# A change to a kernel

A Trainium2 kernel in raw Bass. Each change is traced through the code before it is run; then its result is given, and at the end why.

## The inputs

The reference program's inputs, by name, type and shape:

~~~text
x: float32 [1024, 128]
src: int32 [32768]
dst: int32 [32768]
edge_attr_64: float32 [32768, 64]
L0_gnn_mW1: float32 [320, 256]
L0_gnn_mb1: float32 [256]
L0_gnn_mW2: float32 [256, 256]
L0_gnn_mb2: float32 [256]
L0_gnn_mW3: float32 [256, 128]
L0_gnn_mb3: float32 [128]
L0_gnn_uW1: float32 [384, 256]
L0_gnn_ub1: float32 [256]
L0_gnn_uW2: float32 [256, 256]
L0_gnn_ub2: float32 [256]
L0_gnn_uW3: float32 [256, 128]
L0_gnn_ub3: float32 [128]
L1_gnn_W: float32 [128, 128]
L1_gnn_b: float32 [128]
~~~

## The kernel

This version passes the check below. Parts that the changes do not touch are left out, as marked.

~~~python
from contextlib import ExitStack
import concourse.bass as bass
from concourse import mybir
P = 128
ALU = mybir.AluOpType
ACT = mybir.ActivationFunctionType
F32 = mybir.dt.float32
F32R = mybir.dt.float32r
BF16 = mybir.dt.bfloat16
F16 = mybir.dt.float16
# ... lines 11 to 17 stand in the diff
    ED = edge_attr_t.shape[0]
    H = mW2.shape[0]
    NC = N // P
    KH = H // P
    GT = 4
    GE = GT * P
    GROUPS = TILES // GT
    HB = 512
    NH = N // HB
    HC = NC // NH
    halves_by_m = [(n, m) for n in range(NH) for m in range(KH)]
    VT = 10
    NW = 32
    WD = N // NW
    WK = WD * NC
    KR, KN, KP = 3, 86, 88
    MORE = NW * -(-TILES // VT)
# ... lines 35 to 43 stand in the diff
        def sem(name):
            return ctx.enter_context(nc.semaphore(name))
        bank = [ctx.enter_context(nc.psum_tensor(f"bank{i}", [P, HB], F32)) for i in range(8)]
        acc_bank = bank[0:2]
        z1t_bank = bank[4:6]
        z2_bank = [bank[3], bank[6]]
        msg_bank = bank[7]
        tab_bank = [bank[2], bank[3], bank[0], bank[1]]
# ... lines 52 to 56 left out
        agg_bank = bank[0:4]
# ... lines 58 to 67 stand in the diff
        u1_sb = sb("u1_sb", [P, 3, H])
# ... lines 69 to 76 left out
        ident = sb("ident", [P, P])
# ... lines 78 to 93 stand in the diff
        low_f = sb("low_f", [P, TILES + PAD])
        key_f = sb("key_f", [P, TILES + PAD])
# ... lines 96 to 101 stand in the diff
        back_iota = sb("back_iota", [NW, TILES])
        node_0 = sb("node_0", [NW, 1])
        upto = sb("upto", [NW, NW])
        end_mm = sb("end_mm", [P, 2, 2])
# ... lines 106 to 115 left out
        ct_sb = sb("ct_sb", [P, NC, N])
# ... lines 117 to 121 left out
        deg_in = sb("deg_in", [P, NC])
# ... lines 123 to 128 stand in the diff
        m_hi = sb("m_hi", [P, 2, GT, D], F32R)
        m_lo = sb("m_lo", [P, 2, GT, D], F32R)
        inc = sb("inc", [P, GT, N], F32R)
# ... lines 132 to 134 left out
        w1_hi, w1_lo = inc[:, 1, 0:2 * H], inc[:, 1, 2 * H:4 * H]
# ... lines 136 to 143 stand in the diff
        tail_sb = oh_key[:, :, :, :, :].rearrange("p h t r n -> p (h t r n)").bitcast(F32)
        y_sb = tail_sb[:, 0:N].rearrange("p (c d) -> p c d", c=NC)
        o_sb = tail_sb[:, N:2 * N].rearrange("p (c d) -> p c d", c=NC)
        splits = [
# ... lines 148 to 153 stand in the diff
        ld_idx = sem("ld_idx")
        ld_w1 = sem("ld_w1")
        ld_w = sem("ld_w")
        consts_pool = sem("consts_pool")
# ... lines 158 to 165 left out
        w_hi_ready = sem("w_hi_ready")
        w_lo_ready = sem("w_lo_ready")
        xb_ready = sem("xb_ready")
# ... lines 169 to 177 stand in the diff
        ends_turned = sem("ends_turned")
# ... lines 179 to 193 left out
        into_ready = sem("into_ready")
# ... lines 195 to 203 stand in the diff
        h1_lo_ready = sem("h1_lo_ready")
        z2_psum = sem("z2_psum")
# ... lines 206 to 209 left out
        dist_ready = sem("dist_ready")
        inc_ready = sem("inc_ready")
        scattered = sem("scattered")
# ... lines 213 to 230 left out
        out_ready = sem("out_ready")
# ... lines 232 to 238 stand in the diff
        LAST_W = 2 * (NW - 2) + 1
# ... lines 240 to 243 left out
        FIRST = -2
# ... lines 245 to 251 stand in the diff
        @block.sync
        def _(sp):
            sp.dma_start(x_sb[:, :, :], x.rearrange("(c p) d -> p c d", p=P)).then_inc(ld_x, 16)
# ... lines 255 to 262 stand in the diff
                (ub1_sb[:, :], ub1_cols),
# ... lines 264 to 274 left out
            for to, frm in loads:
                sp.dma_start(to, frm).then_inc(ld_w, 16)
            def load_edges(g, b):
# ... lines 278 to 293 stand in the diff
                sp.dma_start(out[rows, :].rearrange("(c p) d -> p c d", p=P),
                             o_sb[:, 2 * pair:2 * pair + 2, :]).then_inc(stored, 16)
            sp.wait_ge(stored, 16 * NC // 2)
        @block.gpsimd
        def _(pool):
            steps = [0]
            def step(ins):
                steps[0] += 1
                ins.then_inc(pool_step, 1)
                pool.wait_ge(pool_step, steps[0])
            nc.gpsimd.iota(iota_f[:, :], pattern=[[1, N]], base=0, channel_multiplier=0,
                           allow_small_or_imprecise_dtypes=True).then_inc(consts_pool, 1)
            nc.gpsimd.iota(minus_base[:, :], pattern=[[-WK, NW]], base=0, channel_multiplier=0,
                           allow_small_or_imprecise_dtypes=True).then_inc(consts_pool, 1)
# ... lines 308 to 313 stand in the diff
            nc.gpsimd.affine_select(out=upto[:, :], in_=upto[:, :], compare_op=ALU.is_ge, fill=0.0,
                                    base=0, pattern=[[1, NW]], channel_multiplier=-1).then_inc(consts_pool, 1)
            step(nc.gpsimd.memset(ident[:, :], 0.0))
            nc.gpsimd.affine_select(out=ident[:, :], in_=ident[:, :], compare_op=ALU.not_equal, fill=1.0,
# ... lines 318 to 358 stand in the diff
                    mm = nc.tensor.transpose(bank[4][:, half * P:(half + 1) * P], dst_f[:, half * P:(half + 1) * P], ident[:, :])
                mm.then_inc(ends_turned, 1)
            def spread_ends():
# ... lines 362 to 369 stand in the diff
            def turn_starts():
# ... lines 371 to 410 left out
            def update_of_node(k):
# ... lines 412 to 418 stand in the diff
                pairs = [x.rearrange("p (b a n) -> p b a n", a=2, n=PAIR_ATT)
# ... lines 420 to 424 left out
                for w, x in ((u_node_hi, 1), (u_node_lo, 1), (u_node_hi, 2)):
                    for a in range(2):
                        mm = nc.tensor.matmul(pairs[0][:, :, a, :], w[:, 1, part], pairs[x][:, :, 1 - a, :],
                                              start=False, stop=(w is u_node_hi and x == 2), skip_group_check=True)
# ... lines 429 to 449 stand in the diff
                wait(pe, h2_ready, 2 * g + m - 1)
                parts = [(w, a, k) for w, a in ((w2_hi, h1_hi), (w2_lo, h1_hi), (w2_hi, h1_lo)) for k in range(KH)]
                for n, (w, a, k) in enumerate(parts):
                    mm = nc.tensor.matmul(z2_bank[m][:, :], w[:, k, m * P:(m + 1) * P], a[:, b, k, :],
                                          start=(n == 0), stop=(n == len(parts) - 1))
                mm.then_inc(z2_psum, 1)
            def messages(g):
                pe.wait_ge(h2_ready, 2 * g + 2)
                wait(pe, m_lo_ready, g)
                for t in range(GT):
                    for k in range(KH):
                        mm = nc.tensor.matmul(msg_bank[:, t * D:(t + 1) * D], h2_sb[:, k, t * P:(t + 1) * P],
                                              w3_sb[:, k, :], start=(t == 0 and k == 0), stop=(k == KH - 1),
                                              skip_group_check=True)
                mm.then_inc(m_psum, 1)
            def scatter(g, b, t):
                if t == 0:
                    pe.wait_ge(m_lo_ready, g + 1)
                pe.wait_ge(inc_ready, GT * g + (t + 1))
                for part in (m_hi, m_lo):
                    for n in range(NH):
                        mm = nc.tensor.matmul(acc_bank[n][:, :], part[:, b, t, :], inc[:, t, n * HB:(n + 1) * HB],
                                              start=(is_first(g) and t == 0 and part is m_hi), stop=False,
                                              skip_group_check=True)
                mm.then_inc(scattered, 1)
# ... lines 475 to 504 left out
            def group(g, b, i):
                now, nxt, past = exists(g), exists(g + 1), exists(g - 1)
                if now:
                    second_layer(g, b, 0)
                    second_layer(g, b, 1)
                more = isinstance(g, int) and g == LAST_W + 1
                if more:
                    scatter(g - 1, 1 - b, 0)
# ... lines 513 to 523 stand in the diff
                    window(i + 1)
                if past:
                    scatter(g - 1, 1 - b, 1)
                    scatter(g - 1, 1 - b, 2)
                    scatter(g - 1, 1 - b, 3)
            turn_starts()
# ... lines 530 to 536 stand in the diff
                    pe.wait_ge(sum_ready[n], 1)
                nc.tensor.matmul(u1_bank[n][m][:, :], u1_sb[:, 1, m * P:(m + 1) * P], sum_t[:, n * HB:(n + 1) * HB],
                                 start=True, stop=True).then_inc(u1_psum, 1)
            def update_second(n, m):
                if m == 0:
                    pe.wait_ge(u1_ready, KH * (n + 1))
# ... lines 543 to 589 left out
        def _(act):
# ... lines 591 to 593 left out
            for whole, hi, lo in splits[0:W1_SPLITS]:
                nc.scalar.copy(hi, whole).then_inc(w_hi_ready, 1)
            for n in range(NH):
# ... lines 597 to 612 stand in the diff
                nc.scalar.activation(h1_hi[:, b, k, :], z1t_bank[k][:, :], ACT.Relu).then_inc(h1_hi_ready, 1)
            def relu_second(g, m):
# ... lines 615 to 624 stand in the diff
                nc.scalar.copy(m_hi[:, b, :, :].rearrange("p t d -> p (t d)"), msg_bank[:, :]).then_inc(m_hi_ready, 1)
            def group(g, b, i):
                now, nxt, past = exists(g), exists(g + 1), exists(g - 1)
                if now:
                    relu_second(g, 0)
                if past:
                    distance(g - 1, 2)
                if now:
                    relu_second(g, 1)
                if nxt:
                    relu_first(g + 1, 1 - b, 0)
                if past:
# ... lines 637 to 660 stand in the diff
                act.wait_ge(u1_added, k + 1)
                nc.scalar.activation(uh_sb[:, m, n * HB:(n + 1) * HB], uh_sb[:, m, n * HB:(n + 1) * HB],
                                     ACT.Relu).then_inc(u1_ready, 1)
# ... lines 664 to 678 left out
        def _(dve):
            steps = [0]
            def step(ins):
                steps[0] += 1
                ins.then_inc(dve_step, 1)
            def settle():
                dve.wait_ge(dve_step, steps[0])
            def row_stats(rows, chunks, ready):
# ... lines 687 to 693 left out
                nc.vector.tensor_scalar(root[:, 0, part], mv[:, part, 1], LN_EPS, None, ALU.add).then_inc(ready, 1)
            def normalise(rows, chunks, roots, final):
# ... lines 696 to 698 left out
                for c in chunks:
# ... lines 700 to 706 stand in the diff
# ... lines 707 to 709 left out
            for n in range(NH):
                part = slice(n * HB, (n + 1) * HB)
# ... lines 712 to 717 stand in the diff
# ... lines 718 to 727 left out
# ... lines 728 to 739 stand in the diff
                                               h1_hi[:, b, k, :].bitcast(F32), ALU.max,
                                               ALU.subtract).then_inc(h1_lo_ready, 1)
            def low_messages(g, b):
                dve.wait_ge(m_hi_ready, g + 1)
# ... lines 744 to 753 stand in the diff
                now, nxt, past = exists(g), exists(g + 1), exists(g - 1)
                makes = made_in(i) and not (isinstance(g, int) and g == FIRST)
                if makes:
                    tile0 = window_tile(i + 2)
# ... lines 758 to 765 stand in the diff
                    incidence(g - 1, 2)
                if nxt:
                    low_first(g + 1, 1 - b, 0)
                if past:
                    incidence(g - 1, 3)
                if makes:
# ... lines 772 to 777 stand in the diff
                    incidence(g, 0)
# ... lines 779 to 792 stand in the diff
                nc.vector.tensor_scalar(oh_low[:, slot, j, :], iota_h[:, 0:P], low_f[:, bass.ds(tile, 1)], None, ALU.is_equal)
# ... lines 794 to 837 left out
            def degrees():
# ... lines 839 to 843 left out
                step(nc.vector.tensor_tensor(cnt[:, :], deg_in[:, :], deg_out[:, :], ALU.add))
# ... lines 845 to 852 stand in the diff
            step(nc.vector.scalar_tensor_tensor(in_w[:, 0, :], last, node_0[:, :], in_w[:, 0, :], ALU.is_ge, ALU.mult))
# ... lines 854 to 878 left out
            def middles():
# ... lines 880 to 888 left out
# ... lines 889 to 894 stand in the diff
# ... lines 895 to 913 left out
            for half in range(2):
                part = slice(half * MORE // 2, (half + 1) * MORE // 2)
                nc.vector.tensor_copy(more_i[:, 0, part], bank[4 + half][0:1, 0:MORE // 2])
                rows = nc.vector.scalar_tensor_tensor(more_i[:, 1, part], iota_f[0:1, part], float(VT),
# ... lines 918 to 924 stand in the diff
                dve.wait_ge(u1_psum, k + 1)
                nc.vector.tensor_tensor(uh_sb[:, m, n * HB:(n + 1) * HB], u1_bank[n][m][:, :],
                                        uh_sb[:, m, n * HB:(n + 1) * HB], ALU.add).then_inc(u1_added, 1)
# ... lines 928 to 970 left out
def kernel(**inputs):
# ... lines 972 to 975 left out
    tiles = a["src"].shape[0] // P
    def columns(v, n):
        return np.ascontiguousarray(v.reshape(-1, n).T)
    def row(v):
        return np.ascontiguousarray(v.reshape(1, -1))
    L = "L0_gnn_"
    arrays = {
# ... lines 983 to 988 stand in the diff
# ... lines 989 to 1002 left out
~~~

## The check

Each version is built for the chip and then run in the instruction-level simulator with its race detector on. The run must end, and the outputs must be finite and agree with the reference within bounds. A version can fail by a data race, a semaphore race, a deadlock, NaN or inf, wrong values, a read of memory that it has not written, or a refusal by the build. The simulator fills memory that was never written with NaN and refuses most reads of bytes that still belong to an earlier tile. The race detector takes semaphore waits and drains, with what follows from them, as order. Queue order serves between TensorE's matmuls and transposes, except in the row-tile case below; on another engine it does not order a compute instruction's write after an earlier compute instruction's read, whatever the distance. It also counts as data races, when nothing orders them, two engines on one PSUM bank and 32-partition quadrant, reads included; two matmuls from different row tiles of one tiling mode into one bank and quadrant; and two Pool instructions in which different Q7 cores both read or both write the same 16 partitions, the cores being counted from each operand's start partition. A wait on an engine's compute instruction covers its earlier compute instructions. Most reads of SBUF or PSUM bytes last written under another tensor's name are refused, padding included.

## Change 1, to the kernel above

~~~diff
--- before.py
+++ after.py
@@ -11,7 +11,7 @@
 I32 = mybir.dt.int32
 AX_X = mybir.AxisListType.X
 LN_EPS = 1e-5
-def gnn_preln_kernel(nc, x, src_cols, dst_cols, edge_attr_t, mW1, mb1, mW2, mb2_cols, mW3, mb3,
+def gnn_preln_kernel(nc, x, src_cols, dst_cols, dst_row, edge_attr_t, mW1, mb1, mW2, mb2_cols, mW3, mb3,
                      uW1, ub1_cols, uW2, ub2_cols, uW3, ub3, gcn_W, gcn_b, out):
     N, D = x.shape
     TILES = src_cols.shape[1]
@@ -35,9 +35,14 @@
     PAD = 2 * VT
     HOT = 2
     PAIR_ATT = 32
+    NEAR = 32
+    MAIN = GROUPS - 1
+    RING = 4
+    WINS = 4
     assert D == P and 2 * ED == P and H == 2 * P and GROUPS % 2 == 0
     table_a = nc.dram_tensor("table_a", [N, H], F32).ap()
-    table_b = nc.dram_tensor("table_b", [N, H], F32).ap()
+    table_bh = nc.dram_tensor("table_bh", [N, H], F32).ap()
+    table_bl = nc.dram_tensor("table_bl", [N, H], F32).ap()
     with ExitStack() as ctx:
         def sb(name, shape, dt=F32):
             return ctx.enter_context(nc.sbuf_tensor(name, shape, dt))
@@ -58,10 +63,6 @@
         x_sb = sb("x_sb", [P, NC, D])
         ends_i = sb("ends_i", [P, 2, TILES], I32)
         src_i, dst_i = ends_i[:, 0, :], ends_i[:, 1, :]
-        w1_sb = sb("w1_sb", [P, 2, H])
-        w1e_sb = sb("w1e_sb", [P, H])
-        b1_all = sb("b1_all", [P, H])
-        w2_sb = sb("w2_sb", [P, KH, H])
         b2_sb = sb("b2_sb", [P, KH])
         w3_sb = sb("w3_sb", [P, KH, D])
         b3_all = sb("b3_all", [P, D])
@@ -78,16 +79,17 @@
         ones_col = sb("ones_col", [P, 1])
         w2_hi = sb("w2_hi", [P, KH, H], F32R)
         w2_lo = sb("w2_lo", [P, KH, H], F32R)
-        u_node = sb("u_node", [P, 2, H])
-        u_node_hi = sb("u_node_hi", [P, 2, H], F32R)
-        u_node_lo = sb("u_node_lo", [P, 2, H], F32R)
+        w1e_hi = sb("w1e_hi", [P, H], F32R)
+        near_w = sb("near_w", [P, WINS, H], F32R)
+        near_raw = sb("near_raw", [P, 2, H])
+        w1e_lo = near_w[0:ED, 0, :]
         stats = sb("stats", [P, NC, 6])
         mv = sb("mv", [P, NC, 2])
         root = sb("root", [P, 2, NC])
         inv_root = sb("inv_root", [P, 2, NC])
         rstd, dinv = inv_root[:, 0, :], inv_root[:, 1, :]
         h_sb = sb("h_sb", [P, NC, D])
-        tab_sb = sb("tab_sb", [P, NC, 2, H])
+        tab_all = sb("tab_all", [P, 2 * NC * H])
         uh_sb = sb("uh_sb", [P, KH, N])
         src_f = sb("src_f", [P, TILES])
         dst_f = sb("dst_f", [P, TILES])
@@ -96,6 +98,16 @@
         neg_mid = sb("neg_mid", [P, TILES])
         half_gap = sb("half_gap", [P, TILES])
         times = sb("times", [P, TILES])
+        rest = sb("rest", [P, TILES])
+        base_f = sb("base_f", [P, GROUPS])
+        near_f = sb("near_f", [P, GROUPS])
+        base_i = sb("base_i", [1, GROUPS], I32)
+        lane_i = sb("lane_i", [P, 1], I32)
+        lane_f = sb("lane_f", [P, 1])
+        far_g = sb("far_g", [1, 2, GROUPS])
+        far_t = sb("far_t", [1, TILES])
+        far_i = sb("far_i", [1, 1 + GROUPS], I32)
+        ends_v = sb("ends_v", [P, 2, GT], I32)
         part_i = sb("part_i", [P, 2, TILES], I32)
         part_f = sb("part_f", [P, TILES])
         minus_base = sb("minus_base", [P, NW])
@@ -123,6 +135,9 @@
         cnt = sb("cnt", [P, NC])
         cb3 = sb("cb3", [P, NC, D])
         e_raw = sb("e_raw", [P, 2, GE])
+        e_hl = sb("e_hl", [P, 2, GE], F32R)
+        dst_all = sb("dst_all", [P, 2, GE], I32)
+        near_hot = sb("near_hot", [P, 2, GE], F32R)
         h1_hi = sb("h1_hi", [P, 2, KH, GE], F32R)
         h1_lo = sb("h1_lo", [P, 2, KH, GE], F32R)
         h2_sb = sb("h2_sb", [P, KH, GE])
@@ -136,8 +151,17 @@
         iota_f = ct_sb[:, 0, :]
         xb_sb = x_sb
         h_t = cb3[:, :, :].rearrange("p c d -> p (c d)")
-        tab_all = tab_sb[:, :, :, :].rearrange("p c t n -> p (c t n)")
-        got = tab_all.rearrange("p (b t s n) -> p b t s n", b=2, t=GT, s=2)
+        tab_sb = tab_all[:, 0:NC * H].rearrange("p (c n) -> p c n", c=NC)
+        b_hi = h1_hi[:, :, :, :].rearrange("p b k n -> p (b k n)").rearrange("p (c n) -> p c n", c=NC)
+        b_lo = h1_lo[:, :, :, :].rearrange("p b k n -> p (b k n)").rearrange("p (c n) -> p c n", c=NC)
+        u_node_hi = inc[:, 0, 0:2 * H].rearrange("p (k n) -> p k n", k=2)
+        u_node_lo = inc[:, 0, 2 * H:4 * H].rearrange("p (k n) -> p k n", k=2)
+        w1_sb = ct_sb[:, 1, 0:2 * H].rearrange("p (k n) -> p k n", k=2)
+        w2_sb = ct_sb[:, 1, 2 * H:4 * H].rearrange("p (k n) -> p k n", k=2)
+        w1e_sb = ct_sb[:, 2, 0:H]
+        b1_all = ct_sb[:, 2, H:2 * H]
+        u_node = ct_sb[:, 2, 2 * H:4 * H].rearrange("p (k n) -> p k n", k=2)
+        got = tab_all[:, :].rearrange("p (b t n) -> p b t n", b=RING, t=GT)
         u_a = tab_all[:, 0:KH * N].rearrange("p (k n) -> p k n", k=KH)
         sum_t = tab_all[:, KH * N:KH * N + N]
         x1_sb = tab_all[:, KH * N + N:KH * N + 2 * N].rearrange("p (c d) -> p c d", c=NC)
@@ -148,6 +172,7 @@
             (w1_sb[:, :, :].rearrange("p k n -> p (k n)"), w1_hi, w1_lo),
             (u_node[:, :, :], u_node_hi[:, :, :], u_node_lo[:, :, :]),
             (w2_sb[:, :, :], w2_hi[:, :, :], w2_lo[:, :, :]),
+            (w1e_sb, w1e_hi[:, :], w1e_lo),
         ]
         W1_SPLITS = 1
         ld_x = sem("ld_x")
@@ -169,9 +194,13 @@
         u_node_ready = sem("u_node_ready")
         tab_psum = sem("tab_psum")
         tab_a_ready = sem("tab_a_ready")
-        tab_b_ready = sem("tab_b_ready")
+        ld_b1 = sem("ld_b1")
+        b_hi_ready = sem("b_hi_ready")
+        b_lo_ready = sem("b_lo_ready")
         tab_a_stored = sem("tab_a_stored")
-        tab_b_stored = sem("tab_b_stored")
+        b_stored = sem("b_stored")
+        base_ready = sem("base_ready")
+        far_ready = sem("far_ready")
         uh_psum = sem("uh_psum")
         uh_ready = sem("uh_ready")
         ends_ready = sem("ends_ready")
@@ -195,9 +224,16 @@
         into_psum = sem("into_psum")
         cb3_ready = sem("cb3_ready")
         sums_ready = sem("sums_ready")
-        ga_done = [[sem(f"ga_done{b}_{j}") for j in range(GT)] for b in range(2)]
-        gb_done = [[sem(f"gb_done{b}_{j}") for j in range(GT)] for b in range(2)]
-        pair_added = sem("pair_added")
+        ga_done = [[sem(f"ga_done{b}_{j}") for j in range(GT)] for b in range(RING)]
+        near_loaded = [sem("near_loaded0"), sem("near_loaded1")]
+        near_ready = sem("near_ready")
+        dst_loaded = [sem("dst_loaded0"), sem("dst_loaded1")]
+        e_cast = sem("e_cast")
+        e_ready = sem("e_ready")
+        far_idx = sem("far_idx")
+        far_got = sem("far_got")
+        far_half = sem("far_half")
+        far_added = sem("far_added")
         e_loaded = [sem("e_loaded0"), sem("e_loaded1")]
         z1t_psum = sem("z1t_psum")
         h1_hi_ready = sem("h1_hi_ready")
@@ -232,7 +268,7 @@
         stored = sem("stored")
         block = ctx.enter_context(nc.Block())
         def exists(g):
-            return not isinstance(g, int) or 0 <= g < GROUPS
+            return 0 <= g < MAIN
         def wait(engine, semaphore, value):
             if not isinstance(value, int) or value > 0:
                 engine.wait_ge(semaphore, value)
@@ -245,7 +281,7 @@
         def is_first(g):
             return isinstance(g, int) and g == 0
         def run_groups(engine, group, start, after=None):
-            for g in range(start, GROUPS + 1):
+            for g in range(start, MAIN + 1):
                 group(g, g % 2, g // 2)
                 if after and g in after:
                     after[g]()
@@ -255,8 +291,8 @@
             sp.dma_start(dst_i, dst_cols).then_inc(ld_idx, 16)
             sp.dma_start(src_i, src_cols).then_inc(ld_idx, 16)
             sp.dma_start(w1_sb[:, :, :], mW1[0:2 * D, :].rearrange("(k p) n -> p k n", p=P)).then_inc(ld_w1, 16)
+            sp.dma_start(b1_all, mb1.partition_broadcast(P)).then_inc(ld_b1, 16)
             loads = [
-                (b1_all[:, :], mb1.partition_broadcast(P)),
                 (w1e_sb[0:ED, :], mW1[2 * D:2 * D + ED, :]),
                 (w1e_sb[ED:P, :], mW1[2 * D:2 * D + ED, :]),
                 (u1_sb[:, :, :], uW1.rearrange("(k p) n -> p k n", p=P)),
@@ -278,16 +314,38 @@
                 cols = edge_attr_t[:, bass.ds(g * GE, GE)]
                 sp.dma_start(e_raw[0:ED, b, :], cols).then_inc(e_loaded[b], 16)
                 sp.dma_start(e_raw[ED:P, b, :], cols).then_inc(e_loaded[b], 16)
-            load_edges(0, 0)
-            load_edges(1, 1)
+            def load_targets(g, b):
+                sp.dma_start(dst_all[ED:P, b, :], dst_row[:, g * GE:(g + 1) * GE].partition_broadcast(P - ED)).then_inc(dst_loaded[b], 16)
+            def load_near(g):
+                wait(sp, near_ready, g - 1)
+                base = sp.value_load(base_i[0:1, g:g + 1], min_val=0, max_val=N - NEAR)
+                for half, table in enumerate((table_bh, table_bl)):
+                    rows = slice(ED + half * NEAR, ED + (half + 1) * NEAR)
+                    sp.dma_start(near_raw[rows, g % 2, :], table[bass.ds(base, NEAR), :]).then_inc(near_loaded[g % 2], 16)
+            for g in range(2):
+                load_edges(g, g)
+                load_targets(g, g)
             sp.wait_ge(tab_a_ready, NC // 2)
-            sp.dma_start(table_a.rearrange("(c p) n -> p c n", p=P), tab_sb[:, :, 0, :]).then_inc(tab_a_stored, 16)
-            sp.wait_ge(tab_b_ready, NC // 2)
-            sp.dma_start(table_b.rearrange("(c p) n -> p c n", p=P), tab_sb[:, :, 1, :]).then_inc(tab_b_stored, 16)
-            for i in range(GROUPS // 2 - 1):
-                for b in range(2):
-                    sp.wait_ge(z1t_psum, KH * (2 * i + b) + KH)
-                    load_edges(2 * i + b + 2, b)
+            sp.dma_start(table_a.rearrange("(c p) n -> p c n", p=P), tab_sb).then_inc(tab_a_stored, 16)
+            for pair in range(NC // 2):
+                rows = slice(2 * pair * P, 2 * (pair + 1) * P)
+                for ready, part, table in ((b_hi_ready, b_hi, table_bh), (b_lo_ready, b_lo, table_bl)):
+                    sp.wait_ge(ready, pair + 1)
+                    sp.dma_start(table[rows, :].rearrange("(c p) n -> p c n", p=P),
+                                 part[:, 2 * pair:2 * pair + 2, :].bitcast(F32)).then_inc(b_stored, 16)
+            sp.wait_ge(base_ready, 1)
+            sp.wait_ge(b_stored, 16 * NC)
+            for g in range(MAIN):
+                load_near(g)
+                if g + 2 < MAIN:
+                    sp.wait_ge(e_ready, g + 1)
+                    load_edges(g + 2, g % 2)
+                    load_targets(g + 2, g % 2)
+            sp.wait_ge(far_ready, 1)
+            visits = sp.value_load(far_i[0:1, 0:1], min_val=1, max_val=GROUPS)
+            with sp.Fori(0, visits) as v:
+                sp.wait_ge(e_ready, v + MAIN)
+                load_edges(sp.value_load(far_i[0:1, bass.ds(v + 1, 1)], min_val=0, max_val=GROUPS - 1), 1)
             for pair in range(NC // 2):
                 sp.wait_ge(out_ready, pair + 1)
                 rows = slice(2 * pair * P, 2 * (pair + 1) * P)
@@ -308,6 +366,8 @@
             nc.gpsimd.iota(node_0[:, :], pattern=[[0, 1]], base=0, channel_multiplier=WD,
                            allow_small_or_imprecise_dtypes=True).then_inc(consts_pool, 1)
             nc.gpsimd.memset(ones_col[:, :], 1.0).then_inc(consts_pool, 1)
+            nc.gpsimd.iota(lane_i[:, :], pattern=[[0, 1]], base=0, channel_multiplier=1,
+                           allow_small_or_imprecise_dtypes=True).then_inc(consts_pool, 1)
             nc.gpsimd.iota(back_iota[:, :], pattern=[[-1, TILES]], base=TILES, channel_multiplier=0,
                            allow_small_or_imprecise_dtypes=True).then_inc(consts_pool, 1)
             step(nc.gpsimd.memset(upto[:, :], 1.0))
@@ -318,41 +378,43 @@
                                     base=0, pattern=[[-1, P]], channel_multiplier=1).then_inc(consts_pool, 1)
             for k, (whole, hi, lo) in enumerate(splits):
                 if k == W1_SPLITS:
-                    pool.wait_ge(ld_w, 16 * 15)
+                    pool.wait_ge(ld_w, 16 * 14)
                     nc.gpsimd.tensor_tensor(u_node[:, 0, :], u1_sb[:, 0, :], u1_sb[:, 2, :],
                                             ALU.add).then_inc(u_node_ready, 1)
                 pool.wait_ge(w_hi_ready, k + 1)
-                nc.gpsimd.tensor_tensor(lo, whole, hi.bitcast(F32), ALU.subtract).then_inc(w_lo_ready, 1)
+                lanes = slice(0, lo.shape[0])
+                nc.gpsimd.tensor_tensor(lo, whole[lanes], hi[lanes].bitcast(F32), ALU.subtract).then_inc(w_lo_ready, 1)
             pool.wait_ge(ld_idx, 32)
             pool.wait_ge(tab_a_stored, 16)
-            def gather_a(g, t):
-                b, tile = g % 2, g * GT + t
-                nc.gpsimd.indirect_dma_start(
-                    got[:, b, t, 0, :], None, table_a,
-                    bass.IndirectOffsetOnAxis(ap=ends_i[:, 0, tile:tile + 1], axis=0),
-                ).then_inc(ga_done[b][t], 16)
-            def gather_b(g, t):
-                b, tile = g % 2, g * GT + t
-                nc.gpsimd.indirect_dma_start(
-                    got[:, b, t, 1, :], None, table_b,
-                    bass.IndirectOffsetOnAxis(ap=ends_i[:, 1, tile:tile + 1], axis=0),
-                ).then_inc(gb_done[b][t], 16)
-            for t in range(GT):
-                gather_a(0, t)
-            pool.wait_ge(tab_b_stored, 16)
-            for t in range(GT):
-                gather_b(0, t)
-            for g in range(1, GROUPS):
-                if g >= 2:
-                    pool.wait_ge(z1t_psum, KH * (g - 1))
+            def gather_rows(to, table, ends, done):
+                nc.gpsimd.indirect_dma_start(to, None, table, bass.IndirectOffsetOnAxis(ap=ends, axis=0)).then_inc(done, 16)
+            for g in range(MAIN):
+                b = g % RING
+                if g >= RING:
+                    pool.wait_ge(z1t_psum, KH * (g - RING + 1))
                 for t in range(GT):
-                    gather_a(g, t)
-                    gather_b(g, t)
+                    tile = g * GT + t
+                    gather_rows(got[:, b, t, :], table_a, ends_i[:, 0, tile:tile + 1], ga_done[b][t])
+                pool.wait_ge(near_loaded[g % 2], 32 * (g // 2 + 1))
+                nc.gpsimd.tensor_copy(near_w[ED:P, g % WINS, :], near_raw[ED:P, g % 2, :]).then_inc(near_ready, 1)
+            pool.wait_ge(far_ready, 1)
+            visits = pool.value_load(far_i[0:1, 0:1], min_val=1, max_val=GROUPS)
+            with pool.Fori(0, visits) as v:
+                pool.wait_ge(z1t_psum, v * KH + KH * MAIN)
+                at = pool.value_load(far_i[0:1, bass.ds(v + 1, 1)], min_val=0, max_val=GROUPS - 1)
+                nc.gpsimd.tensor_copy(ends_v[:, :, :], ends_i[:, :, bass.ds(at * GT, GT)]).then_inc(far_idx, 1)
+                pool.wait_ge(b_stored, 16 * NC)
+                pool.wait_ge(far_idx, v + 1)
+                for t in range(GT):
+                    gather_rows(got[:, 3, t, :], table_a, ends_v[:, 0, t:t + 1], far_got)
+                    gather_rows(got[:, 0, t, :], table_bh, ends_v[:, 1, t:t + 1], far_got)
+                    gather_rows(got[:, 1, t, :], table_bl, ends_v[:, 1, t:t + 1], far_got)
+                pool.wait_ge(far_got, v * (16 * 3 * GT) + 16 * 3 * GT)
             nc.gpsimd.tensor_tensor(xb_sb[:, :, :], x_sb[:, :, :],
                                     ub3_all[:, :].unsqueeze(1).broadcast_to([P, NC, D]), ALU.add).then_inc(xb_ready, 1)
         @block.tensor
         def _(pe):
-            pe.wait_ge(consts_pool, 7)
+            pe.wait_ge(consts_pool, 8)
             def turn_ends():
                 pe.wait_ge(ends_ready, 1)
                 for half in range(2):
@@ -362,8 +424,8 @@
                 pe.wait_ge(end_mm_ready, 1)
                 for which in range(2):
                     for half in range(2):
-                        col = end_mm[:, half, which:which + 1].broadcast_to([P, NW])
-                        mm = nc.tensor.matmul(bank[5][0:NW, (2 * which + half) * P:(2 * which + half + 1) * P], col,
+                        col = end_mm[:, half, which:which + 1].broadcast_to([P, P])
+                        mm = nc.tensor.matmul(bank[5][:, (2 * which + half) * P:(2 * which + half + 1) * P], col,
                                               ident[:, :], start=(which == 0 and half == 0), stop=True,
                                               skip_group_check=True)
                 mm.then_inc(end_mm_psum, 1)
@@ -412,7 +474,7 @@
                 m, n = k // NH, k % NH
                 if k == 0:
                     pe.wait_ge(w_lo_ready, len(splits))
-                    pe.wait_ge(tab_b_ready, NC // 2)
+                    pe.wait_ge(b_lo_ready, NC // 2)
                 if k >= 2:
                     pe.wait_ge(uh_ready, k - 1)
                 to = bank[k % 2][:, :]
@@ -429,21 +491,47 @@
                 mm.then_inc(uh_psum, 1)
             for k in range(KH * NH):
                 update_of_node(k)
-            def first_layer(g, b, n, k):
-                part = slice(k * P, (k + 1) * P)
+            def edge_part(b, slot):
+                for k in range(KH):
+                    nc.tensor.matmul(z1t_bank[k][:, :], w1e_hi[:, k * P:(k + 1) * P], e_hl[:, b, :], start=True, stop=False,
+                                     skip_group_check=True)
+                for first in range(KH):
+                    k = first
+                    nc.tensor.matmul(z1t_bank[k][:, :], w1e_lo[:, k * P:(k + 1) * P], e_hl[0:ED, b, :],
+                                     start=False, stop=False, skip_group_check=True)
+                    if slot is not None:
+                        k = 1 - first
+                        nc.tensor.matmul(z1t_bank[k][:, :], near_w[ED:P, slot, k * P:(k + 1) * P], near_hot[ED:P, b, :],
+                                         start=False, stop=False, skip_group_check=True)
+            def turn_rows(b, t, k):
+                return nc.tensor.matmul(z1t_bank[k][:, t * P:(t + 1) * P], got[:, b, t, k * P:(k + 1) * P], ident[:, :],
+                                        start=False, stop=True, is_transpose=True, skip_group_check=True)
+            def first_layer(g, k):
                 if k == 0:
-                    pe.wait_ge(e_loaded[b], 32 * (n + 1))
+                    pe.wait_ge(e_ready, g + 1)
+                    pe.wait_ge(near_ready, g + 1)
                     wait(pe, h1_lo_ready, 2 * g)
-                    for h in range(KH):
-                        rows = slice(h * ED, (h + 1) * ED)
-                        nc.tensor.matmul(z1t_bank[h][:, :], w1e_sb[rows, h * P:(h + 1) * P], e_raw[rows, b, :],
-                                         start=True, stop=False, skip_group_check=True)
+                    edge_part(g % 2, g % WINS)
                 for t in range(GT):
-                    if k == 0 and t % 2 == 0:
-                        pe.wait_ge(pair_added, 2 * g + (t // 2 + 1))
-                    mm = nc.tensor.matmul(z1t_bank[k][:, t * P:(t + 1) * P], got[:, b, t, 0, part], ident[:, :],
-                                          start=False, stop=True, is_transpose=True, skip_group_check=True)
+                    if k == 0:
+                        pe.wait_ge(ga_done[g % RING][t], 16 * (g // RING + 1))
+                    mm = turn_rows(g % RING, t, k)
                 mm.then_inc(z1t_psum, 1)
+            def far_group(v):
+                g = v + MAIN
+                pe.wait_ge(e_ready, g + 1)
+                pe.wait_ge(h1_lo_ready, 2 * g)
+                edge_part(1, None)
+                pe.wait_ge(far_added, v + 1)
+                for k in range(KH):
+                    for t in range(GT):
+                        mm = turn_rows(3, t, k)
+                    mm.then_inc(z1t_psum, 1)
+                second_layer(g, 1, 0)
+                second_layer(g, 1, 1)
+                messages(g)
+                for t in range(GT):
+                    scatter(g, 1, t)
             def second_layer(g, b, m):
                 if m == 0:
                     pe.wait_ge(h1_lo_ready, 2 * g + 2)
@@ -513,11 +601,11 @@
                     messages(g)
                     more_windows()
                 if nxt:
-                    first_layer(g + 1, 1 - b, i + b, 0)
+                    first_layer(g + 1, 0)
                 if past and not more:
                     scatter(g - 1, 1 - b, 0)
                 if nxt:
-                    first_layer(g + 1, 1 - b, i + b, 1)
+                    first_layer(g + 1, 1)
                 if now and not more:
                     messages(g)
                 if b == 1 and summed_in(i):
@@ -530,7 +618,11 @@
             list_more()
             pe.wait_ge(uh_ready, KH * NH)
             pe.wait_ge(rows_ready, 2)
-            run_groups(pe, group, FIRST + 1, {LAST_W + 1: count_ends})
+            run_groups(pe, group, FIRST, {LAST_W + 1: count_ends})
+            pe.wait_ge(far_ready, 1)
+            visits = pe.value_load(far_i[0:1, 0:1], min_val=1, max_val=GROUPS)
+            with pe.Fori(0, visits) as v:
+                far_group(v)
             add_bias_of_sums()
             for n, m in halves_by_m:
                 if m == 0:
@@ -597,16 +689,18 @@
                 act.wait_ge(ht_psum, n + 1)
                 nc.scalar.activation(h_hi[:, n * HB:(n + 1) * HB], bank[n][:, :], ACT.Relu).then_inc(h_hi_ready, 1)
             for pair in range(NC // 2):
-                act.wait_ge(tab_psum, pair + 1)
-                nc.scalar.copy(tab_sb[:, 2 * pair:2 * pair + 2, 0, :],
-                               tab_bank[pair][:, :].rearrange("p (c n) -> p c n", c=2)).then_inc(tab_a_ready, 1)
-            act.wait_ge(ld_w, 16 * 15)
+                act.wait_ge(tab_psum, NC // 2 + pair + 1)
+                nc.scalar.copy(b_hi[:, 2 * pair:2 * pair + 2, :],
+                               tab_bank[pair][:, :].rearrange("p (c n) -> p c n", c=2)).then_inc(b_hi_ready, 1)
+            act.wait_ge(ld_w, 16 * 14)
             nc.scalar.activation(u_node[:, 1, :], u1_sb[:, 2, :], ACT.Copy, scale=-1.0).then_inc(u_node_ready, 1)
             for k, (whole, hi, lo) in enumerate(splits):
                 if k >= W1_SPLITS:
                     if k == W1_SPLITS:
                         act.wait_ge(u_node_ready, 2)
                     nc.scalar.copy(hi, whole).then_inc(w_hi_ready, 1)
+            def split_edges(b):
+                nc.scalar.copy(e_hl[:, b, :], e_raw[:, b, :]).then_inc(e_cast, 1)
             def relu_first(g, b, k):
                 act.wait_ge(z1t_psum, KH * g + k + 1)
                 wait(act, z2_psum, 2 * g - 2)
@@ -615,10 +709,11 @@
                 act.wait_ge(z2_psum, 2 * g + m + 1)
                 wait(act, m_psum, g)
                 nc.scalar.activation(h2_sb[:, m, :], z2_bank[m][:, :], ACT.Relu, bias=b2_sb[:, m:m + 1]).then_inc(h2_ready, 1)
-            def distance(g, t):
+            def distance(g, t, tile=None):
                 wait(act, inc_ready, GT * g + (t - 3))
+                tile = g * GT + t if tile is None else tile
                 nc.scalar.activation(dist[:, t, :], iota_h[:, :], ACT.Abs,
-                                     bias=neg_mid[:, bass.ds(g * GT + t, 1)]).then_inc(dist_ready, 1)
+                                     bias=neg_mid[:, bass.ds(tile, 1)]).then_inc(dist_ready, 1)
             def high_messages(g, b):
                 act.wait_ge(m_psum, g + 1)
                 wait(act, scattered, GT * (g - 1))
@@ -637,24 +732,47 @@
                     distance(g - 1, 3)
                 if nxt:
                     relu_first(g + 1, 1 - b, 1)
+                if exists(g + 2):
+                    act.wait_ge(e_loaded[b], 32 * (i + 2))
+                    wait(act, z1t_psum, KH * (g + 1))
+                    split_edges(b)
                 if now:
                     distance(g, 0)
                     high_messages(g, b)
                     distance(g, 1)
                 if b == 1 and summed_in(i):
                     window_out(i + 1)
+            def far_group(v):
+                g = v + MAIN
+                act.wait_ge(e_loaded[1], v * 32 + 32 * (MAIN // 2 + 1))
+                act.wait_ge(z1t_psum, KH * g)
+                split_edges(1)
+                at = act.value_load(far_i[0:1, bass.ds(v + 1, 1)], min_val=0, max_val=GROUPS - 1)
+                for t in range(GT):
+                    distance(g, t, at * GT + t)
+                act.wait_ge(z2_psum, KH * g)
+                for k in range(KH):
+                    act.wait_ge(z1t_psum, KH * g + (k + 1))
+                    nc.scalar.activation(h1_hi[:, 1, k, :], z1t_bank[k][:, :], ACT.Relu).then_inc(h1_hi_ready, 1)
+                relu_second(g, 0)
+                relu_second(g, 1)
+                act.wait_ge(scattered, GT * g)
+                high_messages(g, 1)
             def window_out(w):
                 act.wait_ge(w_psum, w + 1)
                 nc.scalar.copy(ct_sb[:, :, bass.ds(w * WD, WD)],
                                bank[2][:, 0:WK].rearrange("p (d a) -> p a d", a=NC)).then_inc(w_out, 1)
-            group(FIRST, FIRST % 2, FIRST // 2)
             for k in range(KH * NH):
                 m, n = k // NH, k % NH
                 act.wait_ge(uh_psum, k + 1)
                 nc.scalar.activation(uh_sb[:, m, n * HB:(n + 1) * HB], bank[k % 2][:, :], ACT.Identity,
                                      bias=ub1_sb[:, m:m + 1]).then_inc(uh_ready, 1)
             act.wait_ge(mids_ready, 1)
-            run_groups(act, group, FIRST + 1)
+            run_groups(act, group, FIRST)
+            act.wait_ge(far_ready, 1)
+            visits = act.value_load(far_i[0:1, 0:1], min_val=1, max_val=GROUPS)
+            with act.Fori(0, visits) as v:
+                far_group(v)
             act.wait_ge(sums_ready, 1)
             nc.scalar.copy(sum_t[:, 0:HB], acc_bank[0][:, :]).then_inc(sum_ready[0], 1)
             for k, (n, m) in enumerate(halves_by_m):
@@ -700,7 +818,7 @@
                     hh = nc.vector.tensor_scalar(h_sb[:, c, :], rows[:, c, :], mv[:, c, 0:1], rstd[:, c:c + 1],
                                                  ALU.subtract, ALU.mult)
                 hh.then_inc(final, 1)
-            dve.wait_ge(consts_pool, 7)
+            dve.wait_ge(consts_pool, 8)
             step(nc.vector.tensor_copy(iota_h[:, :], iota_f[:, :]))
             dve.wait_ge(ld_x, 16)
             row_stats(x_sb, range(NC), var_ready)
@@ -712,6 +830,12 @@
                 dve.wait_ge(h_hi_ready, n + 1)
                 nc.vector.scalar_tensor_tensor(h_lo[:, part], bank[n][:, :], 0.0, h_hi[:, part].bitcast(F32),
                                                ALU.max, ALU.subtract).then_inc(h_lo_ready, 1)
+            dve.wait_ge(ld_b1, 16)
+            for pair in range(NC // 2):
+                dve.wait_ge(tab_psum, pair + 1)
+                nc.vector.tensor_tensor(tab_sb[:, 2 * pair:2 * pair + 2, :],
+                                        tab_bank[pair][:, :].rearrange("p (c n) -> p c n", c=2),
+                                        b1_all.unsqueeze(1).broadcast_to([P, 2, H]), ALU.add).then_inc(tab_a_ready, 1)
             dve.wait_ge(ld_idx, 32)
             nc.vector.tensor_copy(dst_f[:, :], dst_i).then_inc(ends_ready, 1)
             step(nc.vector.tensor_copy(src_f[:, :], src_i))
@@ -728,12 +852,11 @@
             turned = bank[4][:, 0:2 * P].rearrange("p (h e) -> p h e", h=2)
             step(nc.vector.tensor_reduce(end_mm[:, :, 0], turned, AX_X, ALU.min))
             nc.vector.tensor_reduce(end_mm[:, :, 1], turned, AX_X, ALU.max).then_inc(end_mm_ready, 1)
-            dve.wait_ge(ld_w, 16 * 15)
             for pair in range(NC // 2):
-                dve.wait_ge(tab_psum, NC // 2 + pair + 1)
-                nc.vector.tensor_tensor(tab_sb[:, 2 * pair:2 * pair + 2, 1, :],
+                dve.wait_ge(b_hi_ready, pair + 1)
+                nc.vector.tensor_tensor(b_lo[:, 2 * pair:2 * pair + 2, :],
                                         tab_bank[pair][:, :].rearrange("p (c n) -> p c n", c=2),
-                                        b1_all[:, :].unsqueeze(1).broadcast_to([P, 2, H]), ALU.add).then_inc(tab_b_ready, 1)
+                                        b_hi[:, 2 * pair:2 * pair + 2, :].bitcast(F32), ALU.subtract).then_inc(b_lo_ready, 1)
             def low_first(g, b, k):
                 dve.wait_ge(h1_hi_ready, KH * g + k + 1)
                 nc.vector.scalar_tensor_tensor(h1_lo[:, b, k, :], z1t_bank[k][:, :], 0.0,
@@ -744,10 +867,10 @@
                 nc.vector.tensor_tensor(m_lo[:, b, :, :].rearrange("p t d -> p (t d)"), msg_bank[:, :],
                                         m_hi[:, b, :, :].rearrange("p t d -> p (t d)").bitcast(F32),
                                         ALU.subtract).then_inc(m_lo_ready, 1)
-            def incidence(g, t):
+            def incidence(g, t, tile=None, times=times):
                 dve.wait_ge(dist_ready, GT * g + (t + 1))
                 wait(dve, scattered, GT * g + (t - 3))
-                tile = bass.ds(g * GT + t, 1)
+                tile = bass.ds(g * GT + t if tile is None else tile, 1)
                 nc.vector.tensor_scalar(inc[:, t, :], dist[:, t, :], half_gap[:, tile], times[:, tile],
                                         ALU.is_equal, ALU.mult).then_inc(inc_ready, 1)
             def group(g, b, i):
@@ -758,8 +881,8 @@
                     one_hots(i + 2, tile0, b, (0, 1))
                 if past:
                     incidence(g - 1, 1)
-                if nxt:
-                    add_pairs(g + 1, 1 - b, i + b)
+                if exists(g + 2):
+                    near_one_hot(g + 2, b, i + 1)
                 if makes:
                     one_hots(i + 2, tile0, b, (2,))
                 if past:
@@ -772,6 +895,8 @@
                     one_hots(i + 2, tile0, b, (3,))
                 if nxt:
                     low_first(g + 1, 1 - b, 1)
+                if exists(g + 2):
+                    low_edges(g + 2, b)
                 if makes:
                     one_hots(i + 2, tile0, b, (4,))
                 if now:
@@ -779,14 +904,27 @@
                     low_messages(g, b)
                 if b == 1 and summed_in(i):
                     window_sums(i + 1)
-            def add_pairs(g, b, n):
-                for half in range(2):
-                    tiles = slice(2 * half, 2 * half + 2)
-                    for t in (2 * half, 2 * half + 1):
-                        dve.wait_ge(ga_done[b][t], 16 * (n + 1))
-                        dve.wait_ge(gb_done[b][t], 16 * (n + 1))
-                    nc.vector.tensor_tensor(got[:, b, tiles, 0, :], got[:, b, tiles, 0, :], got[:, b, tiles, 1, :],
-                                            ALU.add).then_inc(pair_added, 1)
+            def near_one_hot(g, b, n):
+                dve.wait_ge(dst_loaded[b], 16 * (n + 1))
+                wait(dve, z1t_psum, KH * (g - 1))
+                nc.vector.tensor_scalar(near_hot[ED:P, b, :], dst_all[ED:P, b, :], near_f[ED:P, g:g + 1], None, ALU.is_equal)
+            def low_edges(g, b):
+                dve.wait_ge(e_cast, g + 1)
+                nc.vector.tensor_tensor(e_hl[ED:P, b, :], e_raw[ED:P, b, :], e_hl[ED:P, b, :].bitcast(F32),
+                                        ALU.subtract).then_inc(e_ready, 1)
+            def far_group(v):
+                g = v + MAIN
+                low_edges(g, 1)
+                at = dve.value_load(far_i[0:1, bass.ds(v + 1, 1)], min_val=0, max_val=GROUPS - 1)
+                for t in range(GT):
+                    incidence(g, t, at * GT + t, rest)
+                dve.wait_ge(far_got, v * (16 * 3 * GT) + 16 * 3 * GT)
+                nc.vector.tensor_tensor(got[:, 3, :, :], got[:, 3, :, :], got[:, 0, :, :], ALU.add).then_inc(far_half, 1)
+                dve.wait_ge(far_half, v + 1)
+                nc.vector.tensor_tensor(got[:, 3, :, :], got[:, 3, :, :], got[:, 1, :, :], ALU.add).then_inc(far_added, 1)
+                low_first(g, 1, 0)
+                low_first(g, 1, 1)
+                low_messages(g, 1)
             def window_tile(w):
                 return dve.value_load(rows_i[0:1, bass.ds(w, 1)], min_val=0, max_val=TILES - 1)
             def one_hot(slot, j, tile, base):
@@ -845,8 +983,35 @@
                 settle()
                 nc.vector.tensor_tensor(cb3[:, :, :], b3_all[:, :].unsqueeze(1).broadcast_to([P, NC, D]),
                                         cnt[:, :].unsqueeze(2).broadcast_to([P, NC, D]), ALU.mult).then_inc(cb3_ready, 1)
-            group(FIRST, FIRST % 2, FIRST // 2)
             dve.wait_ge(end_mm_psum, 1)
+            step(nc.vector.tensor_copy(lane_f[:, :], lane_i[:, :]))
+            step(nc.vector.tensor_reduce(base_f[:, :], bank[5][:, 0:TILES].rearrange("p (g t) -> p g t", t=GT), AX_X, ALU.min))
+            settle()
+            step(nc.vector.tensor_scalar(lane_f[ED + NEAR:P, :], lane_f[ED + NEAR:P, :], -float(NEAR), None, ALU.add))
+            step(nc.vector.tensor_scalar(base_f[:, :], base_f[:, :], float(N - NEAR), None, ALU.min))
+            settle()
+            nc.vector.tensor_copy(base_i[:, :], base_f[0:1, :]).then_inc(base_ready, 1)
+            step(nc.vector.tensor_scalar(near_f[:, :], base_f[:, :], lane_f[:, :], -float(ED), ALU.add, ALU.add))
+            step(nc.vector.tensor_tensor(far_t[:, :].rearrange("p (g t) -> p g t", t=GT),
+                                         bank[5][0:1, TILES:2 * TILES].rearrange("p (g t) -> p g t", t=GT),
+                                         base_f[0:1, :].unsqueeze(2).broadcast_to([1, GROUPS, GT]), ALU.subtract))
+            settle()
+            step(nc.vector.tensor_reduce(far_g[:, 0, :], far_t[:, :].rearrange("p (g t) -> p g t", t=GT), AX_X, ALU.max))
+            step(nc.vector.tensor_scalar(far_g[:, 1, :], iota_f[0:1, 0:GROUPS], -1.0, float(GROUPS), ALU.mult, ALU.add))
+            settle()
+            step(nc.vector.memset(far_g[:, 0, GROUPS - 1:GROUPS], float(N)))
+            settle()
+            step(nc.vector.scalar_tensor_tensor(far_g[:, 1, :], far_g[:, 0, :], float(NEAR) - 0.5, far_g[:, 1, :],
+                                                ALU.is_gt, ALU.mult))
+            settle()
+            step(nc.vector.tensor_reduce(far_t[:, 0:1], far_g[:, 1, :], AX_X, ALU.max))
+            settle()
+            step(nc.vector.tensor_copy(far_i[:, 0:1], far_t[:, 0:1]))
+            step(nc.vector.tensor_scalar(far_t[:, 1:2], far_t[:, 0:1], -1.0, float(GROUPS), ALU.mult, ALU.add))
+            settle()
+            nc.vector.tensor_scalar(far_i[:, 1:1 + GROUPS], iota_f[0:1, 0:GROUPS], far_t[:, 1:2], float(GROUPS - 1),
+                                    ALU.add, ALU.min).then_inc(far_ready, 1)
+            settle()
             first, last = bank[5][0:NW, 0:TILES], bank[5][0:NW, TILES:2 * TILES]
             step(nc.vector.tensor_scalar(in_w[:, 0, :], first, node_0[:, :], float(WD - 1), ALU.subtract, ALU.is_le))
             settle()
@@ -889,6 +1054,18 @@
                 settle()
                 nc.vector.tensor_tensor(half_gap[:, :], half_gap[:, :], part_f[:, :], ALU.max).then_inc(mids_ready, 1)
                 dve.wait_ge(mids_ready, 1)
+                by_group = part_f[:, :].rearrange("p (g t) -> p g t", t=GT)
+                step(nc.vector.tensor_tensor(by_group, dst_f[:, :].rearrange("p (g t) -> p g t", t=GT),
+                                             base_f[:, :].unsqueeze(2).broadcast_to([P, GROUPS, GT]), ALU.subtract))
+                settle()
+                step(nc.vector.tensor_scalar(rest[:, :], part_f[:, :], float(NEAR) - 0.5, None, ALU.is_gt))
+                settle()
+                step(nc.vector.memset(rest[:, MAIN * GT:TILES], 1.0))
+                settle()
+                step(nc.vector.tensor_tensor(rest[:, :], rest[:, :], times[:, :], ALU.mult))
+                settle()
+                step(nc.vector.tensor_tensor(times[:, :], times[:, :], rest[:, :], ALU.subtract))
+                settle()
             middles()
             dve.wait_ge(lo_psum, 1)
             nc.vector.tensor_copy(rows_i[:, :], bank[4][0:1, P:P + NW + 1]).then_inc(rows_ready, 1)
@@ -918,7 +1095,10 @@
                                                       bank[6 + half][0:1, 0:MORE // 2], ALU.mult, ALU.add)
             rows.then_inc(rows_ready, 1)
             dve.wait_ge(rows_ready, 2)
-            run_groups(dve, group, FIRST + 1, {LAST_W: more_windows, LAST_W + 1: degrees})
+            run_groups(dve, group, FIRST, {LAST_W: more_windows, LAST_W + 1: degrees})
+            visits = dve.value_load(far_i[0:1, 0:1], min_val=1, max_val=GROUPS)
+            with dve.Fori(0, visits) as v:
+                far_group(v)
             dve.wait_ge(sums_ready, 2)
             nc.vector.tensor_copy(sum_t[:, HB:N], acc_bank[1][:, :]).then_inc(sum_ready[1], 1)
             for k, (n, m) in enumerate(halves_by_m):
@@ -983,6 +1163,7 @@
         "x": a["x"],
         "src_cols": columns(a["src"], P),
         "dst_cols": columns(a["dst"], P),
+        "dst_row": row(a["dst"]),
         "edge_attr_t": np.ascontiguousarray(a["edge_attr_64"].T),
         "mW1": a[L + "mW1"], "mb1": row(a[L + "mb1"]),
         "mW2": a[L + "mW2"], "mb2_cols": columns(a[L + "mb2"], P),
~~~

### Trace

1. Hunks in order.
- Signature and host side: new input `dst_row`.
- Constants NEAR 32, MAIN, RING 4, WINS 4; `table_b` becomes `table_bh`, `table_bl`.
- SBUF: weight staging tensors removed; `w1e_hi`, `near_w`, `near_raw`, `tab_all`, `e_hl`, `dst_all`, `near_hot` and index tensors added.
- Views: `b_hi`/`b_lo` on `h1_hi`/`h1_lo`, `u_node_hi/lo` on `inc[:, 0]`, staging on `ct_sb[:, 1:3]`, `got` as four ring slots; a fourth split.
- New semaphores; `exists` and `run_groups` end at MAIN.
- SP: `ld_b1`, split table stores, `load_near`, `load_targets`, far loop.
- Pool: `lane_i`, gathers of table A only, `near_w` copy, far loop.
- TensorE: `spread_ends` on 128 partitions of `bank[5]`, `edge_part` and `first_layer` on banks 4 and 5, `far_group`.
- ScalarE: `b_hi`, `split_edges`, far loop.
- VectorE: table A add, `b_lo`, `near_one_hot`, `low_edges`, base/far arithmetic, `rest`.

2. Sizes. P = D = 128, ED = 64, H = 256, KH = 2. The view `tail_sb[:, 0:N]` with c = NC and `acc_bank` of two 512-column banks give N = 1024, NC = 8. `bank[5][:, TILES:2 * TILES]` with two halves of P gives TILES = 256, GROUPS = 64, MAIN = 63. LAST_W + 1 = 62 still exists.

3. Space. Removed: 2 + 1 + 1 + 2 + 6 = 12 KiB. Added: 1 + 4 + 2 + 4 + 4 + 4 = 19 KiB plus about 3.3 KiB of index tensors. Net growth is about 10 KiB per partition. Several allocations are left out, so the total cannot be formed.

4. Counts. `consts_pool` increments: `iota_f`, `minus_base`, `node_0`, `ones_col`, `lane_i`, `back_iota`, `upto`, `ident` make 8, matching both waits. `ld_w` loses one load: 15 becomes 14. `b_stored` gets 4 pairs × 2 × 16 = 128 = `16 * NC`. All agree.

5. Aliases. Does a view get overwritten while in use?
- `b_hi` sits in `h1_hi`. `relu_first(0)` waits `z1t_psum`, which follows `near_ready` 1, which follows `near_loaded`, issued after `sp.wait_ge(b_stored, 16 * NC)`. Ordered; `low_first` follows via `h1_hi_ready`.
- `got` slots 0 and 1 cover `tab_sb`; `pool.wait_ge(tab_a_stored, 16)` precedes the first gather.
- `u_node_hi/lo` in `inc[:, 0]`: `incidence` waits `dist_ready`, and ScalarE issues `distance` only after `act.wait_ge(uh_psum, k + 1)` for the last k.
- `ct_sb[:, 1:3]`: `window_out` waits `w_psum`, which TensorE raises after `pe.wait_ge(w_lo_ready, len(splits))` and after the `b_lo_ready` wait, which covers the earlier VectorE read of `b1_all`.
Each view is read under the name of the tensor that was written. Where `h_hi` and `h_lo` live is left out.

6. Table banks. VectorE now reads table A out of `tab_bank`, raising `tab_a_ready`; ScalarE reads table B after `tab_psum >= NC // 2 + pair + 1`; VectorE reads the same bank after `b_hi_ready`. No two engines overlap on a bank there. VectorE now waits `tab_psum` before raising `ends_ready`; whether `turn_ends` comes before the table matmuls on TensorE is in lines left out.

7. SP/Pool ring. g = 0, 1: `load_near` has no wait, slots 0, 1; Pool waits `near_loaded[g % 2]` at 32. g = 2: SP waits `near_ready >= 1`, so the copy from `near_raw` slot 0 is complete before the reload; Pool waits 64. g = 62: wait 61, Pool waits 1024. `near_raw` rows 64:96 and 96:128 are both written, covering `near_raw[ED:P]`. Slot reuse of `got` and `near_w` at g = 4: `z1t_psum >= 2` means group 0's first layer has finished. `w1e_lo` is `near_w[0:ED, 0]`, disjoint from the copied partitions.

8. Edge operands. ScalarE `group(-2)`: b = 0, i = -1, waits `e_loaded[0] >= 32`; `group(-1)` waits `e_loaded[1] >= 32`; `group(0)` waits 64 and `z1t_psum >= 2` before rewriting `e_hl[:, 0]`. `near_one_hot(2, 0, 1)` waits `dst_loaded[0] >= 32` and `z1t_psum >= 2`. It has no increment, but `low_edges` follows on VectorE and raises `e_ready`, and a wait on an instruction covers earlier ones. That also frees `e_raw` and `dst_all` for SP's reload at `e_ready >= g + 1`. Sound.

9. `edge_part(0, 0)`, first called from TensorE `group(-1)` through `first_layer(0, 0)`. The matmuls, in issue order:
- M1, M2: `w1e_hi`, 128 rows, into banks 4 and 5.
- first = 0: M3 `w1e_lo` with `e_hl[0:ED]`, rows 0:64, into `z1t_bank[0]` = bank 4. M4 `near_w[ED:P]` with `near_hot[ED:P]`, rows 64:128, `k = 1 - first` = 1, bank 5.
- first = 1: M5 rows 0:64 into `z1t_bank[1]` = bank 5. M6 rows 64:128 into bank 4.
M3 to M6 all contract over 64 rows and write 128 partitions × 512 columns. The Trainium skill, "TensorE: Matmul & The Clock Gate", states that the row tile is taken from the operands' start partition and that matmuls in different row groups run concurrently. So M3/M5 are one row tile and M4/M6 the other, in one tiling mode.

10. Does anything order M4 and M5, both on bank 5? They are adjacent, with no `then_inc`, no wait and no drain between them; the next wait is `ga_done`, after M6, raised by a DMA. M3 and M6 share bank 4 with the same absence. Queue order does not serve across row tiles in the check, and the Trainium skill, "PSUM — Partial Sum Buffer", states that different row tiles may not write one bank at once and that software must synchronise them. The removed code sent rows `h * ED` to `z1t_bank[h]`, one row tile per bank. The crossing here separates M3 from M4, but not M4 from M5. This is a conflict on every quadrant of both banks, on every schedule, in group 0.

11. VectorE base/far block. Each read follows a `settle()`; `base_i` and `near_f` only read `base_f`. `lane_f[96:128]` starts on a quadrant. `near_f` on partitions 64..95 and 96..127 both give base + 0..31, matching the hi and lo rows. `visits` lies in 1..64 because the last group is forced far. All four column blocks of `bank[5]` are now written on 128 partitions, so the wider read is initialised.

12. Far loop, v = 0, g = 63. SP waits `e_ready >= 63`, the count after the main loop. Slot 1 was loaded for g = 1, 3, …, 61: 31 loads, 992; ScalarE waits 32 × 32 = 1024, the next load. Pool waits `z1t_psum >= 126` and `far_got` 192. There `slot` is None, so `edge_part` uses one row tile only. These trips come after step 10 in any case. Register use by the many `value_load` calls depends on the builder; the Trainium skill does not say.

13. Weighing. The counts, rings and aliases close on printed lines. A build refusal for space or registers, and a deadlock from the unseen TensorE order in step 6, are possible but not shown. The row-tile conflict M4/M5 on bank 5 (and M3/M6 on bank 4) is certain once group 0's first layer runs. The forecast is a data race in `edge_part`.

Verdict before the run: it fails with a data race (chance of passing: 6 in 100).

### Result

The version failed with a data race.

~~~text
RaceCondition: Serialization hazard (Pool instruction with Q7 core 4 reading SBUF partitions 64-79 then Pool instruction with Q7 core 0 reading SBUF partitions 64-79): the earlier instruction is Pool instruction #19 and engine Pool is only synchronized with Pool instructions through #17 when the current instruction issues; two Q7 cores both reading, or both writing, the same 16 SBUF partitions at the same time can corrupt data and hang the Pool engine (seen on trn2 hardware). Make the Pool engine wait for the earlier instruction's completion before it issues the current one.
Earlier instruction:
I-1420 :  PL TensorTensor wait:S[w_hi_ready]>=3 out=[dt.float32r@w2_lo_set:[[512, 128], [1, 512]]] in=[dt.float32@ct_sb_set+1536:[[8192, 128], [1, 512]], dt.float32@w2_hi_set:[[512, 128], [1, 512]]] op=AluOpType.subtract  update:S[w_lo_ready]++1
Current instruction:
I-1438 :  PL TensorCopy wait:S[near_loaded0]>=32 out=[dt.float32r@near_w_set+65536:[[1024, 64], [1, 256]]] in=[dt.float32@near_raw_set+32768:[[512, 64], [1, 256]]]  update:S[near_ready]++1
~~~

## Trying a fix

The earlier line, Pool #19, is the `w2_lo` subtraction over 128 partitions from 0, so core 4 reads 64-79. The current line copies `near_raw[ED:P]`, starting at 64, so core 0 reads them. Pool is synchronised only through #17; `near_loaded0` comes from SP's DMA and does not cover #19. The change's copy set this off. A repair needs a Pool wait before it: all `len(splits)` = 4 increments of `w_lo_ready` cover #19 and the write side. In the far loop, `z1t_psum` >= 126 follows `near_ready` 63, so `ends_v` is covered. Behind this stands another unordered pair, found in step 10: `edge_part` crosses row tiles on banks 4 and 5. Here both low matmuls are made to complete before the near ones; one semaphore raised by the second low matmul supplies that.

~~~diff
--- before.py
+++ after.py
@@ -235,4 +235,5 @@
         far_half = sem("far_half")
         far_added = sem("far_added")
+        edge_low_done = sem("edge_low_done")
         e_loaded = [sem("e_loaded0"), sem("e_loaded1")]
         z1t_psum = sem("z1t_psum")
@@ -385,4 +386,5 @@
                 lanes = slice(0, lo.shape[0])
                 nc.gpsimd.tensor_tensor(lo, whole[lanes], hi[lanes].bitcast(F32), ALU.subtract).then_inc(w_lo_ready, 1)
+            pool.wait_ge(w_lo_ready, len(splits))
             pool.wait_ge(ld_idx, 32)
             pool.wait_ge(tab_a_stored, 16)
@@ -492,14 +494,15 @@
             for k in range(KH * NH):
                 update_of_node(k)
-            def edge_part(b, slot):
+            def edge_part(b, slot, done=0):
                 for k in range(KH):
                     nc.tensor.matmul(z1t_bank[k][:, :], w1e_hi[:, k * P:(k + 1) * P], e_hl[:, b, :], start=True, stop=False,
                                      skip_group_check=True)
-                for first in range(KH):
-                    k = first
-                    nc.tensor.matmul(z1t_bank[k][:, :], w1e_lo[:, k * P:(k + 1) * P], e_hl[0:ED, b, :],
-                                     start=False, stop=False, skip_group_check=True)
-                    if slot is not None:
-                        k = 1 - first
+                for k in range(KH):
+                    mm = nc.tensor.matmul(z1t_bank[k][:, :], w1e_lo[:, k * P:(k + 1) * P], e_hl[0:ED, b, :],
+                                          start=False, stop=False, skip_group_check=True)
+                if slot is not None:
+                    mm.then_inc(edge_low_done, 1)
+                    pe.wait_ge(edge_low_done, done)
+                    for k in range(KH):
                         nc.tensor.matmul(z1t_bank[k][:, :], near_w[ED:P, slot, k * P:(k + 1) * P], near_hot[ED:P, b, :],
                                          start=False, stop=False, skip_group_check=True)
@@ -512,5 +515,5 @@
                     pe.wait_ge(near_ready, g + 1)
                     wait(pe, h1_lo_ready, 2 * g)
-                    edge_part(g % 2, g % WINS)
+                    edge_part(g % 2, g % WINS, g + 1)
                 for t in range(GT):
                     if k == 0:
~~~

The Pool wait covers every full-height subtraction before the first copy from partition 64. Later copies share that start partition. In group g the low matmuls raise `edge_low_done` to g + 1 before the near ones issue; the next group's low matmuls follow `h1_lo_ready`, hence the near ones. The far loop passes None and neither raises nor waits. The new risks are one more semaphore and a fault further on that the early stop hid, in the far loop or in numerical agreement. Chance of passing: 72 in 100.

The patched version failed with a data race.

~~~text
RaceCondition: Serialization hazard (Pool instruction with Q7 core 4 reading SBUF partitions 64-79 then Pool instruction with Q7 core 0 reading SBUF partitions 64-79): the earlier instruction completes at semaphore $149 >= 16 and engine Pool has only waited for $149 >= 0 when the current instruction issues; two Q7 cores both reading, or both writing, the same 16 SBUF partitions at the same time can corrupt data and hang the Pool engine (seen on trn2 hardware). Make the Pool engine wait for the earlier instruction's completion before it issues the current one.
Earlier instruction:
[cut]
~~~

### A second try, on top of the first

The first fault is gone and a second pair it hid now shows; the first patch fell short. The message is cut before both instructions. Its semaphore completes at 16, a DMA's count, so the earlier one is likely an indirect gather: its `ends_i` column covers 128 partitions from 0, core 4 reading 64-79, and it completes on `ga_done[b][t]`, which Pool never awaits. The later one is still the near copy, core 0 reading 64-79. The next group's gathers after a copy form the reverse pair. A repair must order both directions or take the half-height copy off Pool. ScalarE suits: `group(g)` already waits `z1t_psum` >= 2(g + 1), which frees slot (g + 2) % 4, and `near_loaded[b]` >= 32(i + 2) admits that copy. Pool's remaining printed operands start at 0.

~~~diff
--- before.py
+++ after.py
@@ -398,6 +398,4 @@
                     tile = g * GT + t
                     gather_rows(got[:, b, t, :], table_a, ends_i[:, 0, tile:tile + 1], ga_done[b][t])
-                pool.wait_ge(near_loaded[g % 2], 32 * (g // 2 + 1))
-                nc.gpsimd.tensor_copy(near_w[ED:P, g % WINS, :], near_raw[ED:P, g % 2, :]).then_inc(near_ready, 1)
             pool.wait_ge(far_ready, 1)
             visits = pool.value_load(far_i[0:1, 0:1], min_val=1, max_val=GROUPS)
@@ -740,4 +738,6 @@
                     wait(act, z1t_psum, KH * (g + 1))
                     split_edges(b)
+                    act.wait_ge(near_loaded[b], 32 * (i + 2))
+                    nc.scalar.copy(near_w[ED:P, (g + 2) % WINS, :], near_raw[ED:P, b, :]).then_inc(near_ready, 1)
                 if now:
                     distance(g, 0)
~~~

No printed Pool instruction now starts at partition 64, so both directions of the pair vanish. ScalarE makes 63 copies, groups 0 to 62, in order, so every `near_ready` wait keeps its meaning. SP's load for group g + 2 needs `e_ready` g + 2, raised by VectorE after ScalarE's `group(g - 1)` cast, so no cycle closes. The first copy needs `base_ready` and `b_stored`, both ahead of the loop. Untested far trips and numerical bounds remain the risk. Chance of passing: 77 in 100.

The patched version passed the check.

The run confirms that the copy works on ScalarE; the patched version was not run on a chip. The patch cures the Pool fault. The first try's Pool wait on `w_lo_ready` stays, though no printed Pool pair needs it now. `edge_low_done` gives up the overlap of low and near matmuls, and no run tested it alone. "A repair must order both directions or take the half-height copy off Pool" is too strong: a full-height copy from partition 0 would match cores too, given another place for `w1e_lo` and written data in `near_raw[0:ED]`. The first try's "A repair needs a Pool wait before it" is too strong as well: the last patch takes the copy off Pool.

## Why change 1 failed

The deciding rule, from the check and the messages: Q7 cores are counted from an operand's start partition, and two different cores that both read, or both write, the same 16 partitions need a wait, even on different tensors. The first message's subtract stood safely in the original kernel, where the printed Pool compute operands all start at partition 0, so each core kept to its own partitions.

The second run extends the rule: here a Pool instruction whose completion is counted in sixteens, likely an indirect gather, falls under it as well. With the copy on ScalarE and no wait added between a gather and the next Pool instruction, the check passes, which fits the reading that the gathers were the other side.

The message reports harm seen on trn2.

The row-tile rule stands apart: queue order does not serve between matmuls of different row tiles of one tiling mode on one bank and quadrant. The original kernel's edge matmuls kept one 64-row tile per bank; the patched version puts a completion wait between the two.

The trace in hindsight. The outcome was reached by a wrong cause. Steps 9 and 10 decided it, on the row-tile conflict in `edge_part`. That conflict follows from the code but no run showed it: `first_layer` waits on `near_ready`, which the failing copy raises, and the first try already separated the matmuls. Step 7 checked that copy's bytes, not its start partition against earlier Pool instructions, gathers included.

False: step 13, "The counts, rings and aliases close on printed lines"; the ring's first copy is unordered against I-1420. Step 3, "about 3.3 KiB"; the index tensors sum to 3628 bytes, 3.5 KiB.

The patched version was built, with the change's tensors and `value_load` calls in place, which settles the space and register doubts. Steps 5 and 6 rested partly on left-out lines.

To carry over. When a change adds a Pool instruction, or moves the partition at which one of its operands starts, list the Pool instructions around it, indirect gathers with their offset operands included, in which a different core reads, or writes, the same 16 partitions because the operand starts elsewhere, and find a wait on the earlier one's completion that reaches Pool before the later one; disjoint tensors do not close this check.
